# Readiness waits before the Gram matmuls of each 128-sample tile in a DLRM tower with one-hot and gathered embeddings

A Trainium2 kernel in raw Bass, reviewed for correctness before it was run.

## The reference

~~~python
import numpy as np
import jax
import jax.numpy as jnp
def _softmax(x, axis=-1):
    return jax.nn.softmax(x, axis=axis)
def _gelu(x):
    return jax.nn.gelu(x, approximate=True)
def _silu(x):
    return jax.nn.silu(x)
def _sigmoid(x):
    return jax.nn.sigmoid(x)
def _layernorm(x, axis=-1, eps=1e-05):
    m = jnp.mean(x, axis=axis, keepdims=True)
    v = jnp.var(x, axis=axis, keepdims=True)
    return (x - m) / jnp.sqrt(v + eps)
def _scatter_add(tgt, idx, src, axis=0):
    return tgt.at[idx].add(src)
def _segment_sum(src, seg, n):
    return jax.ops.segment_sum(src, seg, n)
kernel_name = 'mk_dlrm_tower_d1_rec_r8_d43d44'
def setup_inputs(seed: int=0):
    np.random.seed(seed)
    _w = jnp.asarray
    def _rec_inputs():
        import jax
        import jax.numpy as jnp
        _tk = jax.random.key(seed)
        ids = jnp.stack([jax.random.randint(jax.random.fold_in(_tk, 200 + f), (512,), 0, v, jnp.int32) for f, v in enumerate([12500, 125000, 1000, 1250, 12500, 12500, 1000, 1000, 1000, 1250, 1250, 12500, 12500, 1000, 12500, 1250, 12500, 12500, 12500, 1000, 1000, 1000, 1000, 1000, 1000, 1000])], axis=1)
        tbl_0 = 0.05 * jax.random.normal(jax.random.fold_in(_tk, 500 + 0), (12500, 128), jnp.float32)
        tbl_1 = 0.05 * jax.random.normal(jax.random.fold_in(_tk, 500 + 1), (125000, 128), jnp.float32)
        tbl_2 = 0.05 * jax.random.normal(jax.random.fold_in(_tk, 500 + 2), (1000, 128), jnp.float32)
        tbl_3 = 0.05 * jax.random.normal(jax.random.fold_in(_tk, 500 + 3), (1250, 128), jnp.float32)
        tbl_4 = 0.05 * jax.random.normal(jax.random.fold_in(_tk, 500 + 4), (12500, 128), jnp.float32)
        tbl_5 = 0.05 * jax.random.normal(jax.random.fold_in(_tk, 500 + 5), (12500, 128), jnp.float32)
        tbl_6 = 0.05 * jax.random.normal(jax.random.fold_in(_tk, 500 + 6), (1000, 128), jnp.float32)
        tbl_7 = 0.05 * jax.random.normal(jax.random.fold_in(_tk, 500 + 7), (1000, 128), jnp.float32)
        tbl_8 = 0.05 * jax.random.normal(jax.random.fold_in(_tk, 500 + 8), (1000, 128), jnp.float32)
        tbl_9 = 0.05 * jax.random.normal(jax.random.fold_in(_tk, 500 + 9), (1250, 128), jnp.float32)
        tbl_10 = 0.05 * jax.random.normal(jax.random.fold_in(_tk, 500 + 10), (1250, 128), jnp.float32)
        tbl_11 = 0.05 * jax.random.normal(jax.random.fold_in(_tk, 500 + 11), (12500, 128), jnp.float32)
        tbl_12 = 0.05 * jax.random.normal(jax.random.fold_in(_tk, 500 + 12), (12500, 128), jnp.float32)
        tbl_13 = 0.05 * jax.random.normal(jax.random.fold_in(_tk, 500 + 13), (1000, 128), jnp.float32)
        tbl_14 = 0.05 * jax.random.normal(jax.random.fold_in(_tk, 500 + 14), (12500, 128), jnp.float32)
        tbl_15 = 0.05 * jax.random.normal(jax.random.fold_in(_tk, 500 + 15), (1250, 128), jnp.float32)
        tbl_16 = 0.05 * jax.random.normal(jax.random.fold_in(_tk, 500 + 16), (12500, 128), jnp.float32)
        tbl_17 = 0.05 * jax.random.normal(jax.random.fold_in(_tk, 500 + 17), (12500, 128), jnp.float32)
        tbl_18 = 0.05 * jax.random.normal(jax.random.fold_in(_tk, 500 + 18), (12500, 128), jnp.float32)
        tbl_19 = 0.05 * jax.random.normal(jax.random.fold_in(_tk, 500 + 19), (1000, 128), jnp.float32)
        tbl_20 = 0.05 * jax.random.normal(jax.random.fold_in(_tk, 500 + 20), (1000, 128), jnp.float32)
        tbl_21 = 0.05 * jax.random.normal(jax.random.fold_in(_tk, 500 + 21), (1000, 128), jnp.float32)
        tbl_22 = 0.05 * jax.random.normal(jax.random.fold_in(_tk, 500 + 22), (1000, 128), jnp.float32)
        tbl_23 = 0.05 * jax.random.normal(jax.random.fold_in(_tk, 500 + 23), (1000, 128), jnp.float32)
        tbl_24 = 0.05 * jax.random.normal(jax.random.fold_in(_tk, 500 + 24), (1000, 128), jnp.float32)
        tbl_25 = 0.05 * jax.random.normal(jax.random.fold_in(_tk, 500 + 25), (1000, 128), jnp.float32)
        _rk = jax.random.fold_in(_tk, 7)
        r_bottom_output = -0.000520686 + 1.00062 * jax.random.normal(jax.random.fold_in(_rk, 101), (512, 128), jnp.float32)
        W_top1 = 0.0456912 * jax.random.normal(jax.random.fold_in(_tk, 801), (479, 512), jnp.float32)
        W_top2 = 0.0441942 * jax.random.normal(jax.random.fold_in(_tk, 802), (512, 256), jnp.float32)
        W_top3 = 0.0625 * jax.random.normal(jax.random.fold_in(_tk, 803), (256, 1), jnp.float32)
        b_top1 = jnp.zeros((512,), jnp.float32)
        b_top2 = jnp.zeros((256,), jnp.float32)
        return (r_bottom_output, ids, tbl_0, tbl_1, tbl_2, tbl_3, tbl_4, tbl_5, tbl_6, tbl_7, tbl_8, tbl_9, tbl_10, tbl_11, tbl_12, tbl_13, tbl_14, tbl_15, tbl_16, tbl_17, tbl_18, tbl_19, tbl_20, tbl_21, tbl_22, tbl_23, tbl_24, tbl_25, W_top1, b_top1, W_top2, b_top2, W_top3)
    r_bottom_output, ids, tbl_0, tbl_1, tbl_2, tbl_3, tbl_4, tbl_5, tbl_6, tbl_7, tbl_8, tbl_9, tbl_10, tbl_11, tbl_12, tbl_13, tbl_14, tbl_15, tbl_16, tbl_17, tbl_18, tbl_19, tbl_20, tbl_21, tbl_22, tbl_23, tbl_24, tbl_25, W_top1, b_top1, W_top2, b_top2, W_top3 = _rec_inputs()
    def _L0_rec_setup():
        import jax, jax.numpy as jnp
        import numpy as np
        NUM_FEATURES = 27
        _TRIU_I, _TRIU_J = np.triu_indices(NUM_FEATURES, k=1)
        key = jax.random.key(seed)
        k1, k2 = jax.random.split(key)
        bottom_output = jax.random.normal(k1, (2048, 128), dtype=jnp.float32)
        embeddings = jax.random.normal(k2, (2048, 26, 128), dtype=jnp.float32)
        return {'bottom_output': bottom_output, 'embeddings': embeddings}
    _L0_rec_all = _L0_rec_setup()
    _L0_rec_in = {k: v for k, v in _L0_rec_all.items() if k in ()}
    del _L0_rec_all
    return {'r_bottom_output': r_bottom_output, 'ids': ids, 'tbl_0': tbl_0, 'tbl_1': tbl_1, 'tbl_2': tbl_2, 'tbl_3': tbl_3, 'tbl_4': tbl_4, 'tbl_5': tbl_5, 'tbl_6': tbl_6, 'tbl_7': tbl_7, 'tbl_8': tbl_8, 'tbl_9': tbl_9, 'tbl_10': tbl_10, 'tbl_11': tbl_11, 'tbl_12': tbl_12, 'tbl_13': tbl_13, 'tbl_14': tbl_14, 'tbl_15': tbl_15, 'tbl_16': tbl_16, 'tbl_17': tbl_17, 'tbl_18': tbl_18, 'tbl_19': tbl_19, 'tbl_20': tbl_20, 'tbl_21': tbl_21, 'tbl_22': tbl_22, 'tbl_23': tbl_23, 'tbl_24': tbl_24, 'tbl_25': tbl_25, 'W_top1': W_top1, 'b_top1': b_top1, 'W_top2': W_top2, 'b_top2': b_top2, 'W_top3': W_top3}
def reference(r_bottom_output, ids, tbl_0, tbl_1, tbl_2, tbl_3, tbl_4, tbl_5, tbl_6, tbl_7, tbl_8, tbl_9, tbl_10, tbl_11, tbl_12, tbl_13, tbl_14, tbl_15, tbl_16, tbl_17, tbl_18, tbl_19, tbl_20, tbl_21, tbl_22, tbl_23, tbl_24, tbl_25, W_top1, b_top1, W_top2, b_top2, W_top3):
    import jax
    import jax.numpy as jnp
    def _L0_rec_ref(bottom_output, embeddings):
        import jax, jax.numpy as jnp
        import numpy as np
        NUM_FEATURES = 27
        _TRIU_I, _TRIU_J = np.triu_indices(NUM_FEATURES, k=1)
        all_emb = jnp.concatenate([bottom_output[:, None, :], embeddings], axis=1)
        gram = jnp.einsum('bfd,bgd->bfg', all_emb, all_emb)
        return gram[:, _TRIU_I, _TRIU_J]
    e = jnp.stack([tbl_0[ids[:, 0]], tbl_1[ids[:, 1]], tbl_2[ids[:, 2]], tbl_3[ids[:, 3]], tbl_4[ids[:, 4]], tbl_5[ids[:, 5]], tbl_6[ids[:, 6]], tbl_7[ids[:, 7]], tbl_8[ids[:, 8]], tbl_9[ids[:, 9]], tbl_10[ids[:, 10]], tbl_11[ids[:, 11]], tbl_12[ids[:, 12]], tbl_13[ids[:, 13]], tbl_14[ids[:, 14]], tbl_15[ids[:, 15]], tbl_16[ids[:, 16]], tbl_17[ids[:, 17]], tbl_18[ids[:, 18]], tbl_19[ids[:, 19]], tbl_20[ids[:, 20]], tbl_21[ids[:, 21]], tbl_22[ids[:, 22]], tbl_23[ids[:, 23]], tbl_24[ids[:, 24]], tbl_25[ids[:, 25]]], axis=1)
    z = _L0_rec_ref(r_bottom_output, e)
    z = z.reshape(z.shape[0], -1)
    h = jnp.concatenate([z, r_bottom_output], axis=1)
    h = jnp.maximum(h @ W_top1 + b_top1, 0.0)
    h = jnp.maximum(h @ W_top2 + b_top2, 0.0)
    y = h @ W_top3
    return y
_drawn_inputs = setup_inputs
def setup_inputs(seed=0):
    import zlib
    import numpy as np
    out = dict(_drawn_inputs(seed))
    spreads = {'b_top1': (0.0, 0.1), 'b_top2': (0.0, 0.1)}
    factors = {}
    for name, (base, spread) in spreads.items():
        noise = np.random.default_rng([zlib.crc32(name.encode()), seed]).standard_normal(out[name].shape)
        drawn = base * np.exp(spread * noise) if base else spread * noise
        out[name] = jnp.asarray(drawn.astype(out[name].dtype))
    for name, factor in factors.items():
        out[name] = (out[name] * factor).astype(out[name].dtype)
    return out
~~~

## The kernel before

This version read memory that it had not written, or went out of bounds:

~~~text
RuntimeError: Attempt to read data for sbuf tensor embT (id: 15) accessed memory that's partially uninitialized
~~~

~~~python
from contextlib import ExitStack
import concourse.bass as bass
from concourse import mybir
F32 = mybir.dt.float32
F32R = mybir.dt.float32r
I32 = mybir.dt.int32
ALU = mybir.AluOpType
ACT = mybir.ActivationFunctionType
P = 128
B = 512
D = 128
TILES = B // P
LAST = TILES - 1
VOCAB = [12500, 125000, 1000, 1250, 12500, 12500, 1000, 1000, 1000, 1250, 1250, 12500, 12500, 1000, 12500, 1250, 12500,
         12500, 12500, 1000, 1000, 1000, 1000, 1000, 1000, 1000]
NTAB = len(VOCAB)
NF = NTAB + 1
PAIRS = NF * (NF - 1) // 2
CHUNKS = 8
TROWS = 1000
TP = TROWS // CHUNKS
ONEHOT = 6
ONEHOT_TABLES = [f for f in range(NTAB) if VOCAB[f] == TROWS][:ONEHOT]
GATHER_TABLES = [f for f in range(NTAB) if f not in ONEHOT_TABLES]
SLOT_TABLE = [None] + ONEHOT_TABLES + GATHER_TABLES
GATHERED = len(GATHER_TABLES)
FIRST_GATHERED = 1 + ONEHOT
QUADS = (GATHERED + 3) // 4
SLOT = 32
PACK = P // SLOT
HALF = 64
NMM = HALF // PACK
COLS = NF - 1
KG = (COLS + 3) // 4
H1, H2 = 512, 256
N1, N2 = H1 // P, H2 // P
LATE_QUADS = 1
EARLY_COLS = FIRST_GATHERED + 4 * (QUADS - LATE_QUADS) - 1
LATE_COLS = COLS - EARLY_COLS
EARLY_KG = EARLY_COLS // 4
def quad_slots(q):
    first = FIRST_GATHERED + 4 * q
    return range(first, min(first + 4, NF))
def plan():
    steps = [("bottom", 0, 0)]
    for i in range(max(ONEHOT, QUADS)):
        if i < ONEHOT:
            steps.append(("onehot", 0, i))
        if i < QUADS:
            steps.append(("quad", 0, i))
    for t in range(1, TILES):
        prev = [("gram", t - 1, 0), ("gram", t - 1, 1), ("layer1", t - 1, 0), ("layer2", t - 1, 0), ("layer3", t - 1, 0)]
        for q in range(QUADS):
            if t == LAST and q == QUADS - 1:
                steps += prev
                prev = []
                steps.append(("gram", LAST, 0))
            elif prev:
                steps.append(prev.pop(0))
            steps.append(("quad", t, q))
        steps += prev
    return steps + [("gram", LAST, 1), ("late_gram", LAST, 0), ("early_layer1", LAST, 0), ("late_layer1", LAST, 0),
                    ("late_layer2", LAST, 0), ("late_layer3", LAST, 0)]
STEPS = plan()
TURNS = [s for s in STEPS if s[0] in ("bottom", "onehot", "quad", "late_gram")]
def turn(step, t, i):
    return TURNS.index((step, t, i))
def build(nc, bottom, ids, ids_onehot, tables, w1_pairs, w1_bottom, b1, w2, b2, w3, out):
    ctx = ExitStack()
    with ctx:
        def sb(name, shape, dt=F32):
            return ctx.enter_context(nc.sbuf_tensor(name, shape, dt))
        def ps(name, shape, dt=F32):
            return ctx.enter_context(nc.psum_tensor(name, shape, dt))
        def sem(name):
            return ctx.enter_context(nc.semaphore(name))
        idx = sb("idx", [P, TILES, NTAB], I32)
        idb = sb("idb", [TP, ONEHOT, B], I32)
        rowid = sb("rowid", [TP, CHUNKS])
        raw = sb("raw", [TP, 2, CHUNKS, D])
        hi = sb("hi", [TP, 2, CHUNKS, D], F32R)
        lo = sb("lo", [TP, 2, CHUNKS, D], F32R)
        pick = sb("pick", [TP, CHUNKS, B], F32R)
        bot = sb("bot", [P, TILES, D])
        emb = sb("emb", [P, 2, GATHERED, D])
        embT = sb("embT", [P, B, SLOT])
        pairs = sb("pairs", [P, KG, B])
        w1p = sb("w1p", [P, KG, H1])
        w1b = sb("w1b", [P, H1])
        w2s = sb("w2s", [P, N1, H2])
        w3s = sb("w3s", [P, N2])
        b1s = sb("b1s", [P, N1])
        b2s = sb("b2s", [P, N2])
        h1 = sb("h1", [P, 2, N1, P])
        h2 = sb("h2", [P, 2, N2, P])
        y = sb("y", [1, B])
        ident = sb("ident", [P, P])
        turn_ps = ps("turn_ps", [P, 2, 4, P])
        gram_ps = ps("gram_ps", [P, NMM, P])
        h1_ps = ps("h1_ps", [P, N1, P])
        h2_ps = ps("h2_ps", [P, 4, P])
        s_idx = sem("s_idx")
        s_idb = sem("s_idb")
        s_bottom = sem("s_bottom")
        s_raw = [sem(f"s_raw_{b}") for b in range(2)]
        s_w1 = sem("s_w1")
        s_w2 = sem("s_w2")
        s_gather = [[sem(f"s_gather_{t}_{q}") for q in range(QUADS)] for t in range(TILES)]
        s_ident0 = sem("s_ident0")
        s_ident = sem("s_ident")
        s_rowid = sem("s_rowid")
        s_pad = sem("s_pad")
        s_hi = sem("s_hi")
        s_lo = sem("s_lo")
        s_pick = sem("s_pick")
        s_picked = sem("s_picked")
        s_turn = sem("s_turn")
        s_turnD = sem("s_turnD")
        s_turnA = sem("s_turnA")
        s_gram = sem("s_gram")
        s_pairD = sem("s_pairD")
        s_pairA = sem("s_pairA")
        s_h1mm = sem("s_h1mm")
        s_h1 = sem("s_h1")
        s_h2mm = sem("s_h2mm")
        s_h2 = sem("s_h2")
        s_ymm = sem("s_ymm")
        s_y = sem("s_y")
        s_last1mm = sem("s_last1mm")
        s_last1D = sem("s_last1D")
        s_last1A = sem("s_last1A")
        s_last2mm = sem("s_last2mm")
        s_last2D = sem("s_last2D")
        s_last2A = sem("s_last2A")
        s_out = sem("s_out")
        block = ctx.enter_context(nc.Block())
        def load_table(eng, k):
            f = ONEHOT_TABLES[k]
            src = tables[f].rearrange("(p c) d -> p c d", c=CHUNKS)
            whole = TP // 16 * 16
            eng.dma_start(raw[0:whole, k % 2], src[0:whole]).then_inc(s_raw[k % 2], 16)
            eng.dma_start(raw[whole:TP, k % 2], src[whole:TP]).then_inc(s_raw[k % 2], 16)
        @block.sync
        def _(sp):
            sp.dma_start(idx[:], ids.rearrange("(t p) f -> p t f", p=P)).then_inc(s_idx, 16)
            load_table(sp, 0)
            sp.dma_start(bot[:], bottom.rearrange("(t p) d -> p t d", p=P)).then_inc(s_bottom, 16)
            load_table(sp, 1)
            for k in range(2, ONEHOT):
                sp.wait_ge(s_lo, k - 1)
                load_table(sp, k)
                if k == 3:
                    sp.dma_start(w1p[:], w1_pairs).then_inc(s_w1, 16)
            sp.dma_start(w1b[:], w1_bottom).then_inc(s_w1, 16)
            sp.dma_start(b1s[:], b1).then_inc(s_w1, 16)
            sp.dma_start(w2s[:], w2.rearrange("(k p) n -> p k n", p=P)).then_inc(s_w2, 16)
            sp.dma_start(b2s[:], b2).then_inc(s_w2, 16)
            sp.dma_start(w3s[:], w3).then_inc(s_w2, 16)
            sp.wait_ge(s_y, TILES)
            sp.dma_start(out.rearrange("b o -> o b"), y[:]).then_inc(s_out, 16)
            sp.wait_ge(s_out, 16)
        @block.gpsimd
        def _(pool):
            nc.gpsimd.memset(ident[:], 0.0).then_inc(s_ident0, 1)
            nc.gpsimd.iota(rowid[:], [[1, CHUNKS]], base=0, channel_multiplier=CHUNKS,
                           allow_small_or_imprecise_dtypes=True).then_inc(s_rowid, 1)
            pool.wait_ge(s_ident0, 1)
            nc.gpsimd.affine_select(out=ident[:], in_=ident[:], compare_op=ALU.not_equal, fill=1.0, base=0,
                                    pattern=[[-1, P]], channel_multiplier=1).then_inc(s_ident, 1)
            pool.wait_ge(s_idx, 16)
            for t in range(TILES):
                for q in range(QUADS):
                    if t >= 2:
                        pool.wait_ge(s_turn, turn("quad", t - 2, q) + 1)
                    for slot in quad_slots(q):
                        f = SLOT_TABLE[slot]
                        pool.indirect_dma_start(
                            emb[:, t % 2, slot - FIRST_GATHERED, :], None, tables[f],
                            bass.IndirectOffsetOnAxis(ap=idx[:, t, f:f + 1], axis=0),
                        ).then_inc(s_gather[t][q], 16)
        def wait_turns(eng, n):
            eng.wait_ge(s_turnD, n // 2 + 1)
            if n:
                eng.wait_ge(s_turnA, (n + 1) // 2)
        @block.tensor
        def _(pe):
            def bank_free(n):
                if n >= 2:
                    pe.wait_ge(s_turnA if n % 2 else s_turnD, n // 2)
            def turn_bottom(n):
                bank_free(n)
                pe.wait_ge(s_ident, 1)
                pe.wait_ge(s_bottom, 16)
                for t in range(TILES):
                    last = nc.tensor.transpose(turn_ps[:, n % 2, t, :], bot[:, t, :], ident[:])
                last.then_inc(s_turn, 1)
            def turn_quad(n, t, q):
                bank_free(n)
                slots = quad_slots(q)
                pe.wait_ge(s_gather[t][q], 16 * len(slots))
                for k, slot in enumerate(slots):
                    last = nc.tensor.transpose(turn_ps[:, n % 2, k, :], emb[:, t % 2, slot - FIRST_GATHERED, :], ident[:])
                last.then_inc(s_turn, 1)
            def onehot(n, k):
                bank_free(n)
                pe.wait_ge(s_hi, k + 1)
                pe.wait_ge(s_lo, k + 1)
                acc = turn_ps[:, n % 2, :, :].rearrange("p t b -> p (t b)")
                for c in range(CHUNKS):
                    pe.wait_ge(s_pick, k * CHUNKS + c + 1)
                    nc.tensor.matmul(acc, hi[:, k % 2, c, :], pick[:, c, :], start=(c == 0), stop=False)
                    last = nc.tensor.matmul(acc, lo[:, k % 2, c, :], pick[:, c, :], start=False, stop=(c == CHUNKS - 1))
                    if c < CHUNKS - 1:
                        last.then_inc(s_picked, 1)
                last.then_inc(s_turn, 1)
            def gram(t, h):
                g = 2 * t + h
                wait_turns(pe, turn("quad", t, QUADS - 1 - (LATE_QUADS if t == LAST else 0)))
                if t == 0:
                    pe.wait_ge(s_pad, 1)
                if g:
                    pe.wait_ge(s_pairD, g)
                    pe.wait_ge(s_pairA, g)
                cols = EARLY_COLS if t == LAST else COLS
                for m in range(NMM):
                    b0 = t * P + h * HALF + m * PACK
                    last = nc.tensor.matmul(gram_ps[:, m, 0:PACK * cols],
                                            embT[:, b0:b0 + PACK, :].rearrange("p b s -> p (b s)"),
                                            embT[:, b0:b0 + PACK, 1:1 + cols], start=True, stop=True)
                last.then_inc(s_gram, 1)
            def late_gram(n):
                bank_free(n)
                wait_turns(pe, turn("quad", LAST, QUADS - 1))
                w = PACK * LATE_COLS
                bank = turn_ps[:, n % 2, :, :].rearrange("p t b -> p (t b)")
                for m in range(P // PACK):
                    b0 = LAST * P + m * PACK
                    last = nc.tensor.matmul(bank[:, m * w:(m + 1) * w],
                                            embT[:, b0:b0 + PACK, :].rearrange("p b s -> p (b s)"),
                                            embT[:, b0:b0 + PACK, 1 + EARLY_COLS:NF], start=True, stop=True)
                last.then_inc(s_turn, 1)
            def layer1_part(acc, t, n, first, end):
                bs = slice(t * P, (t + 1) * P)
                ns = slice(n * P, (n + 1) * P)
                for g in range(first, end):
                    rows = P if g < 0 else min(4, COLS - 4 * g) * SLOT
                    last = nc.tensor.matmul(acc, w1b[:, ns] if g < 0 else w1p[0:rows, g, ns],
                                            embT[:, bs, 0] if g < 0 else pairs[0:rows, g, bs],
                                            start=(g < 0), stop=(g == KG - 1))
                return last
            def layer1(t):
                if t == 0:
                    pe.wait_ge(s_w1, 48)
                pe.wait_ge(s_pairD, 2 * t + 2)
                pe.wait_ge(s_pairA, 2 * t + 2)
                if t:
                    pe.wait_ge(s_h1, N1 * t)
                for n in range(N1):
                    last = layer1_part(h1_ps[:, n, :], t, n, -1, KG)
                last.then_inc(s_h1mm, 1)
            def layer2(t):
                if t == 0:
                    pe.wait_ge(s_w2, 48)
                pe.wait_ge(s_h1, N1 * (t + 1))
                if t:
                    pe.wait_ge(s_h2, N2 * t)
                    pe.wait_ge(s_y, t)
                for n in range(N2):
                    for k in range(N1):
                        last = nc.tensor.matmul(h2_ps[:, n, :], w2s[:, k, n * P:(n + 1) * P], h1[:, t % 2, k, :],
                                                start=(k == 0), stop=(k == N1 - 1))
                last.then_inc(s_h2mm, 1)
            def layer3(t):
                pe.wait_ge(s_h2, N2 * (t + 1))
                for k in range(N2):
                    last = nc.tensor.matmul(h2_ps[0:1, N2, :], w3s[:, k:k + 1], h2[:, t % 2, k, :],
                                            start=(k == 0), stop=(k == N2 - 1))
                last.then_inc(s_ymm, 1)
            last1 = [gram_ps[:, 4 * n, :] for n in range(N1)]
            last2 = [h2_ps[:, 0, :], h1_ps[:, 0, :]]
            for step, t, i in STEPS:
                if step == "bottom":
                    turn_bottom(turn(step, t, i))
                if step == "onehot":
                    onehot(turn(step, t, i), i)
                if step == "quad":
                    turn_quad(turn(step, t, i), t, i)
                if step == "gram":
                    gram(t, i)
                if step == "layer1":
                    layer1(t)
                if step == "layer2":
                    layer2(t)
                if step == "layer3":
                    layer3(t)
                if step == "late_gram":
                    late_gram(turn(step, t, i))
                if step == "early_layer1":
                    pe.wait_ge(s_pairD, 2 * TILES)
                    pe.wait_ge(s_pairA, 2 * TILES)
                    for n in range(N1):
                        layer1_part(last1[n], t, n, -1, EARLY_KG)
                if step == "late_layer1":
                    pe.wait_ge(s_pairD, 2 * TILES + 1)
                    pe.wait_ge(s_pairA, 2 * TILES + 1)
                    for n in range(N1):
                        layer1_part(last1[n], t, n, EARLY_KG, KG).then_inc(s_last1mm, 1)
                if step == "late_layer2":
                    pe.wait_ge(s_h2, N2 * LAST)
                    pe.wait_ge(s_y, LAST)
                    for k in range(N1):
                        pe.wait_ge(s_last1A if k % 2 else s_last1D, k // 2 + 1)
                        for n in range(N2):
                            last = nc.tensor.matmul(last2[n], w2s[:, k, n * P:(n + 1) * P], h1[:, t % 2, k, :],
                                                    start=(k == 0), stop=(k == N1 - 1))
                            if k == N1 - 1:
                                last.then_inc(s_last2mm, 1)
                if step == "late_layer3":
                    for k in range(N2):
                        pe.wait_ge(s_last2A if k % 2 else s_last2D, 1)
                        last = nc.tensor.matmul(gram_ps[0:1, 0, :], w3s[:, k:k + 1], h2[:, t % 2, k, :],
                                                start=(k == 0), stop=(k == N2 - 1))
                    last.then_inc(s_ymm, 1)
        def move_turned(copy, n, step, t, i, done):
            if step == "bottom":
                src, dst = turn_ps[:, n % 2, :, :].rearrange("p t b -> p (t b)"), embT[:, :, 0]
            elif step == "onehot":
                src, dst = turn_ps[:, n % 2, :, :].rearrange("p t b -> p (t b)"), embT[:, :, 1 + i]
            else:
                slots = quad_slots(i)
                src = turn_ps[:, n % 2, 0:len(slots), :]
                dst = embT[:, t * P:(t + 1) * P, slots[0]:slots[-1] + 1].rearrange("p b s -> p s b")
            copy(dst, src).then_inc(done, 1)
        def move_pairs(copy, products, b0, nb, samples, first_col, end_col, done):
            cols = end_col - first_col
            for s in samples:
                for r in range(4):
                    own = [c for c in range(first_col, end_col) if c % 4 == r]
                    if not own:
                        continue
                    at = s * cols + own[0] - first_col
                    src = products[s * SLOT:(s + 1) * SLOT, :, at:at + 4 * (len(own) - 1) + 1:4]
                    dst = pairs[r * SLOT:(r + 1) * SLOT, own[0] // 4:own[0] // 4 + len(own), b0 + s:b0 + nb:PACK]
                    last = copy(dst.rearrange("p g m -> p m g"), src)
            last.then_inc(done, 1)
        def move_gram(copy, t, h, samples, done):
            cols = EARLY_COLS if t == LAST else COLS
            move_pairs(copy, gram_ps[:, :, 0:PACK * cols], t * P + h * HALF, HALF, samples, 0, cols, done)
        def move_late(copy, n, samples, done):
            w = PACK * LATE_COLS
            bank = turn_ps[:, n % 2, :, :].rearrange("p t b -> p (t b)")[:, 0:w * (P // PACK)]
            move_pairs(copy, bank.rearrange("p (m w) -> p m w", w=w), LAST * P, P, samples, EARLY_COLS, COLS, done)
        @block.vector
        def _(dve):
            def prepare(k):
                for c in range(CHUNKS):
                    if k:
                        if c < CHUNKS - 1:
                            dve.wait_ge(s_picked, (k - 1) * (CHUNKS - 1) + c + 1)
                        else:
                            dve.wait_ge(s_turn, turn("onehot", 0, k - 1) + 1)
                    nc.vector.tensor_scalar(pick[:, c, :], idb[:, k, :], rowid[:, c:c + 1], None,
                                            ALU.is_equal).then_inc(s_pick, 1)
            def low_parts(k):
                dve.wait_ge(s_hi, k + 1)
                nc.vector.tensor_tensor(lo[:, k % 2], raw[:, k % 2], hi[:, k % 2], ALU.subtract).then_inc(s_lo, 1)
            dve.wait_ge(s_rowid, 1)
            dve.wait_ge(s_idb, 16)
            prepare(0)
            low_parts(0)
            for step, t, i in STEPS:
                if step == "onehot" and i + 1 < ONEHOT:
                    prepare(i + 1)
                    low_parts(i + 1)
                if step == "onehot" and i == 0:
                    nc.vector.memset(embT[:, :, NF:SLOT], 0.0)
                    nc.vector.memset(embT[:, LAST * P:B, 1 + EARLY_COLS:NF], 0.0).then_inc(s_pad, 1)
                if step in ("bottom", "onehot", "quad"):
                    n = turn(step, t, i)
                    if n % 2 == 0:
                        dve.wait_ge(s_turn, n + 1)
                        if step == "quad" and t == LAST and i >= QUADS - LATE_QUADS:
                            dve.wait_ge(s_pad, 1)
                            dve.wait_ge(s_gram, 2 * TILES)
                        move_turned(nc.vector.tensor_copy, n, step, t, i, s_turnD)
                if step == "gram":
                    dve.wait_ge(s_gram, 2 * t + i + 1)
                    move_gram(nc.vector.tensor_copy, t, i, (0, 1), s_pairD)
                if step == "late_gram":
                    n = turn(step, t, i)
                    dve.wait_ge(s_turn, n + 1)
                    move_late(nc.vector.tensor_copy, n, (0, 1), s_pairD)
                if step == "late_layer1":
                    for n in range(0, N1, 2):
                        dve.wait_ge(s_last1mm, n + 1)
                        nc.vector.tensor_scalar(h1[:, t % 2, n, :], gram_ps[:, 4 * n, :], b1s[:, n:n + 1], 0.0,
                                                ALU.add, ALU.max).then_inc(s_last1D, 1)
                if step == "late_layer2":
                    dve.wait_ge(s_last2mm, 1)
                    nc.vector.tensor_scalar(h2[:, t % 2, 0, :], h2_ps[:, 0, :], b2s[:, 0:1], 0.0,
                                            ALU.add, ALU.max).then_inc(s_last2D, 1)
                if step == "late_layer3":
                    dve.wait_ge(s_ymm, TILES)
                    nc.vector.tensor_copy(y[:, t * P:(t + 1) * P], gram_ps[0:1, 0, :]).then_inc(s_y, 1)
        @block.scalar
        def _(act):
            act.dma_start(idb[:].rearrange("p k b -> p (k b)"),
                          ids_onehot.rearrange("k b -> (k b)").partition_broadcast(TP)).then_inc(s_idb, 16)
            def high_parts(k):
                if k >= 2:
                    act.wait_ge(s_turn, turn("onehot", 0, k - 2) + 1)
                act.wait_ge(s_raw[k % 2], 32 * (k // 2 + 1))
                nc.scalar.copy(hi[:, k % 2], raw[:, k % 2]).then_inc(s_hi, 1)
            high_parts(0)
            for step, t, i in STEPS:
                if step == "onehot" and i + 1 < ONEHOT:
                    high_parts(i + 1)
                if step in ("bottom", "onehot", "quad"):
                    n = turn(step, t, i)
                    if n % 2:
                        act.wait_ge(s_turn, n + 1)
                        if step == "quad" and t == LAST and i >= QUADS - LATE_QUADS:
                            act.wait_ge(s_pad, 1)
                            act.wait_ge(s_gram, 2 * TILES)
                        move_turned(nc.scalar.copy, n, step, t, i, s_turnA)
                if step == "gram":
                    act.wait_ge(s_gram, 2 * t + i + 1)
                    move_gram(nc.scalar.copy, t, i, (2, 3), s_pairA)
                if step == "late_gram":
                    n = turn(step, t, i)
                    act.wait_ge(s_turn, n + 1)
                    move_late(nc.scalar.copy, n, (2, 3), s_pairA)
                if step == "layer1":
                    act.wait_ge(s_h1mm, t + 1)
                    for n in range(N1):
                        nc.scalar.activation(h1[:, t % 2, n, :], h1_ps[:, n, :], ACT.Relu,
                                             bias=b1s[:, n:n + 1]).then_inc(s_h1, 1)
                if step == "layer2":
                    act.wait_ge(s_h2mm, t + 1)
                    for n in range(N2):
                        nc.scalar.activation(h2[:, t % 2, n, :], h2_ps[:, n, :], ACT.Relu,
                                             bias=b2s[:, n:n + 1]).then_inc(s_h2, 1)
                if step == "layer3":
                    act.wait_ge(s_ymm, t + 1)
                    nc.scalar.copy(y[:, t * P:(t + 1) * P], h2_ps[0:1, N2, :]).then_inc(s_y, 1)
                if step == "late_layer1":
                    for n in range(1, N1, 2):
                        act.wait_ge(s_last1mm, n + 1)
                        nc.scalar.activation(h1[:, t % 2, n, :], gram_ps[:, 4 * n, :], ACT.Relu,
                                             bias=b1s[:, n:n + 1]).then_inc(s_last1A, 1)
                if step == "late_layer2":
                    act.wait_ge(s_last2mm, 2)
                    nc.scalar.activation(h2[:, t % 2, 1, :], h1_ps[:, 0, :], ACT.Relu,
                                         bias=b2s[:, 1:2]).then_inc(s_last2A, 1)
def kernel(**inputs):
    import numpy as np
    import concourse.bacc as bacc
    from concourse.bass_utils import run_bass_kernel_spmd
    feature = np.array([0] + [f + 1 for f in SLOT_TABLE[1:]])
    i, j = np.triu_indices(NF, k=1)
    low, high = np.minimum(feature[i], feature[j]), np.maximum(feature[i], feature[j])
    row = low * NF - low * (low + 1) // 2 + high - low - 1
    w1 = np.asarray(inputs["W_top1"])
    w1_pairs = np.zeros((P, KG, H1), w1.dtype)
    w1_pairs[SLOT * ((j - 1) % 4) + i, (j - 1) // 4] = w1[row]
    laid = {
        "bottom": inputs["r_bottom_output"],
        "ids": inputs["ids"],
        "ids_onehot": np.asarray(inputs["ids"])[:, ONEHOT_TABLES].T,
        "w1_pairs": w1_pairs,
        "w1_bottom": w1[PAIRS:],
        "b1": np.asarray(inputs["b_top1"]).reshape(N1, P).T,
        "w2": inputs["W_top2"],
        "b2": np.asarray(inputs["b_top2"]).reshape(N2, P).T,
        "w3": np.asarray(inputs["W_top3"]).reshape(N2, P).T,
    }
    for f in range(NTAB):
        laid[f"tbl_{f}"] = inputs[f"tbl_{f}"]
    nc = bacc.Bacc("TRN2", target_bir_lowering=False, num_devices=1)
    arrays, aps = {}, {}
    for name, a in laid.items():
        a = np.ascontiguousarray(a)
        arrays[f"in_{name}"] = a
        aps[name] = nc.dram_tensor(f"in_{name}", a.shape, mybir.dt.from_np(a.dtype), kind="ExternalInput").ap()
    out = nc.dram_tensor("out_y", (B, 1), F32, kind="ExternalOutput").ap()
    build(nc, aps["bottom"], aps["ids"], aps["ids_onehot"], [aps[f"tbl_{f}"] for f in range(NTAB)], aps["w1_pairs"],
          aps["w1_bottom"], aps["b1"], aps["w2"], aps["b2"], aps["w3"], out)
    r = run_bass_kernel_spmd(nc, [arrays], core_ids=[0])
    return r.results[0]["out_y"]
~~~

## The change

The Gram matmuls of a tile read all 32 slots of `embT`, so, the late quad of the last tile apart, they must start only once every turn that fills that tile has been copied out of PSUM. The new helper `last_turn(t)` searches `TURNS` for the highest turn belonging to tile `t`, leaving out the late quad of the last tile and the late Gram turn. `gram` then waits on that turn instead of on the last gathered quad, so tile 0 also waits for the bottom and one-hot turns, wherever the plan places them.

~~~diff
--- before.py
+++ after.py
@@ -64,8 +64,11 @@
 STEPS = plan()
 TURNS = [s for s in STEPS if s[0] in ("bottom", "onehot", "quad", "late_gram")]
 def turn(step, t, i):
     return TURNS.index((step, t, i))
+def last_turn(t):
+    return max(n for n, (step, u, q) in enumerate(TURNS)
+               if u == t and step != "late_gram" and not (t == LAST and q >= QUADS - LATE_QUADS))
 def build(nc, bottom, ids, ids_onehot, tables, w1_pairs, w1_bottom, b1, w2, b2, w3, out):
     ctx = ExitStack()
     with ctx:
         def sb(name, shape, dt=F32):
@@ -214,9 +217,9 @@
                         last.then_inc(s_picked, 1)
                 last.then_inc(s_turn, 1)
             def gram(t, h):
                 g = 2 * t + h
-                wait_turns(pe, turn("quad", t, QUADS - 1 - (LATE_QUADS if t == LAST else 0)))
+                wait_turns(pe, last_turn(t))
                 if t == 0:
                     pe.wait_ge(s_pad, 1)
                 if g:
                     pe.wait_ge(s_pairD, g)
~~~

## The check

The check is the build for the chip, then a run in the instruction-level simulator with its race detector on. The run must end, and the outputs must be finite and agree with the reference within bounds. The ways it can end:

A. it passes
B. a data race: two accesses to the same memory (SBUF, PSUM or DRAM) that nothing orders, a PSUM bank conflict among them
C. a semaphore race: a wait that different increments can meet, or an increment or clear that is not ordered with a wait and can change what the wait sees
D. deadlock or hang: instructions wait on each other for ever, whether the build finds the cycle, the simulator stops, or the run times out
E. NaN or inf turns up in an output or on the way
F. wrong values: finite, but they differ from the reference by more than the check allows
G. a read of memory that was never written or still holds another tile's data, or an access out of bounds
H. the build refuses the kernel: no space, an operand or instruction that the hardware rules do not allow, or a check of the builder such as low-precision accumulation
I. the chip stops the program with an error

## The review, before the run

**Constants.** ONEHOT=6, GATHERED=20, QUADS=5, EARLY_COLS=22, LATE_COLS=4, KG=7, EARLY_KG=5. Tile 0 owns turns 0–11: bottom 0, one-hots on 1,3,…,11, quads on 2,4,…,10. Quads of tiles 1, 2 and 3 are turns 12–16, 17–21 and 22–26. `late_gram` is turn 27.

**The changed wait.**
- Previously tile 0 waited on turn 10 (`s_turnD`≥6, `s_turnA`≥5). Turn 11, one-hot 5 copied by ACT into slot 6, was left out, which matches the reported read of `embT`.
- Now `last_turn(0)`=11 gives `s_turnD`≥6 (turns 0..10 even) and `s_turnA`≥6 (1..11 odd). This is exact.
- `last_turn(1)`=16 gives 9 and 8. `last_turn(2)`=21 gives 11 and 11.
- `last_turn(3)`=25 gives 13 and 13; turn 26 is excluded by `q >= QUADS - LATE_QUADS`.

**Uninitialised reads.**
- Slots 27–31, and slots 23–26 of the last tile, are memset on DVE. `s_pad` rises on the second memset and tile 0's Gram waits for it.
- Bottom and one-hot copies cover all 512 samples.
- `pairs` for g=6 is read on 64 rows only, and columns 24 and 25 fill exactly those.
- In the last tile g=5 has rows 0–63 from columns 20, 21 and rows 64–127 from late columns 22, 23. `late_layer1` waits for 9 on both pair semaphores.

**Deadlock.**
- Turn 11 needs only one-hot inputs and `s_turnA`≥5. ACT copies it before its own `gram(0,0)` step, so the stronger wait adds no cycle.
- At the tail, DVE's turn 26 copy waits `s_gram`≥8. PE's `gram(3,1)` needs both pair counts at 7, and DVE does the `gram(3,0)` move before turn 26.
- `late_gram` needs `s_turnD`≥14 and `s_turnA`≥13, both reachable.
- PE, DVE and ACT walk the same `STEPS`; `bank_free` always asks for turn n−2, which its engine has passed.

**PSUM.**
- The tensors take 2+4+1+1 = 8 banks.
- `gram_ps` is rewritten only after `s_pairD`/`s_pairA`≥g. `last1[n]` uses one bank per group, so an open accumulation is not cleared by another group's start.
- `late_gram` packs 32×16 = 512 columns into one bank with no later accumulation.
- `last2` reuses `h2_ps` and `h1_ps`. Their readers are covered by `s_h2`≥6, `s_y`≥3 and the earlier `s_h1`≥12 in `layer2(2)`.
- `late_layer3` writes bank 0 of `gram_ps` after both `s_last1D` counts.

**SBUF reuse.**
- `emb` is guarded by `turn("quad", t - 2, q) + 1`.
- `raw` is guarded by `s_lo`≥k−1, `hi` by the turn of one-hot k−2, and `pick` by `s_picked` or the turn.
- `h1` and `h2` halves are ordered through PE's program order.
- The late quad's overwrite of zeros in `embT` waits for `s_pad` and all eight Grams.

**Semaphores.** Shared DMA semaphores are awaited only at full totals: `s_w1` 48, `s_w2` 48, each gather 64, `s_raw` 32 per table. Refills start only after the previous table is consumed. `s_y` has ACT and DVE increments, but DVE's comes after PE's last wait, and SP waits for all four.

**Layout and numerics.** The triangular row formula is correct for the permuted slots. Unused entries of `w1_pairs` are zero and meet finite values. The hi/lo split keeps one-hot selection near fp32. Bias and ReLU agree on both engines.

**Least trusted place.** `move_pairs` and `move_gram` run after the point where the earlier run stopped. DVE (samples 0, 1) and ACT (samples 2, 3) read one PSUM bank concurrently and write interleaved columns of `pairs`. Partitions 0–63 and 64–127 are different quadrants, which the Trainium skill's PSUM page measures as collision-free. The written columns, `b0+s` with stride 4, are disjoint. A detector working by whole bank or bounding range would object; an exact one would not.

Chances: A 0.86, B 0.05, C 0.01, D 0.02, E 0.01, F 0.02, G 0.02, H 0.005, I 0.005.

Forecast: A

## The result

The version passed the check.

## Why

**The changed wait.** The plan gives tile 0 turns 0 to 11: bottom on 0, one-hots on the odd turns, quads on 2, 4, 6, 8 and 10. The old line waited on `turn("quad", t, QUADS - 1 - ...)`, which is turn 10 for tile 0. `wait_turns` turned that into `s_turnD`≥6 and `s_turnA`≥5. Turn 11, the sixth one-hot, is copied by ACT into slot 6 of `embT` as the sixth `s_turnA` increment, so nothing held `gram(0,0)` for it.

`last_turn(0)` is 11, which gives `s_turnD`≥6 and `s_turnA`≥6. For tiles 1, 2 and 3 it returns 16, 21 and 25, the same turns as the old line. The effective change is one count on one semaphore for tile 0.

The two runs decide this. The version before stopped on a partially uninitialised read of `embT`, and with only this wait changed the check passes.

**The exclusions in `last_turn`.** In PE's order, `gram(3,0)` comes before the late quad's transposes, turn 26. Without `not (t == LAST and q >= QUADS - LATE_QUADS)` the function would return 26, and PE would wait at `gram(3,0)` for `s_turnD`≥14. The fourteenth increment is DVE's copy of turn 26, which waits for `s_turn`≥27 from PE's later transposes. PE would wait for work behind its own wait. Leaving out `step != "late_gram"` would do the same with turn 27. Neither slip was run.

**The late quad's overwrite.** Slots 23 to 26 of the last tile hold zeros during its early Grams. `dve.wait_ge(s_gram, 2 * TILES)` keeps the copy of turn 26 behind all eight Grams. `gram(3,1)` can still run, because it needs turn 25 and pair counts of 7, and DVE's move for `gram(3,0)` precedes its turn 26 copy. Dropping the wait would let the copy race with `gram(3,1)` (not run).

**PSUM reuse in the tail.** `last1[n]` takes `gram_ps[:, 4 * n, :]`, one bank per open group, so another group's `start` cannot clear its partial sum. Stepping by 1 would put four open groups into one bank, and the later starts would spoil the earlier sums (not run). `early_layer1` waits for pair counts of 8 before it overwrites the Grams, and `late_layer1` waits for 9.

**Shared bank reads.** `move_pairs` reads 32 partitions per sample: DVE 0 to 63, ACT 64 to 127. The halves are different quadrants, and the written columns of `pairs` are disjoint by sample. The race detector accepted this.

**Not settled.** The error names the tensor, not the bytes or the reading instruction. Slot 6 is inferred from the counts and from the pass after the change. The size of the final error against the reference is not shown.

## On a chip

A simulator pass does not show that DVE and ACT can read one `gram_ps` bank together on silicon, although the Trainium skill's PSUM page reports measured pairs in different quadrants of a bank as clean. It also leaves open whether the first pad `memset` has always landed when the second raises `s_pad`: the code gives the first no increment of its own, and no chip run of this kernel is shown.

## The review in hindsight

The forecast was right. The deciding step was counting the turns: "Turn 11, one-hot 5 copied by ACT into slot 6, was left out", followed by the new thresholds for all four tiles and the check that the stronger wait "adds no cycle". That tied the earlier error to one missing `s_turnA` count and showed that the count can be reached.

It also worked through the tail, where a wait on turn 26 would have hung, and noted that turn 26 is excluded.

One real gap is that the list of SBUF reuse leaves out `lo`. It is safe: `low_parts(k)` follows `prepare(k)` on DVE, and the last chunk of `prepare(k)` waits for the turn of one-hot k−1, so PE has finished with the half that one-hot k−2 read.

The place named as least trusted, the shared reads in `move_pairs`, held. The reason the review gave, separate quadrants and disjoint columns, is what the code shows.

## What to carry to other kernels

When one wait stands for many producers, list every writer of the buffer in program order and check that the awaited count covers the last one on each engine. Here the last quad was turn 10, but the last writer of tile 0 was the one-hot on turn 11, on the other engine. When a wait is made stronger, check also that its producer does not sit behind the waiting engine's own later instructions.
